# A change to a kernel

A Trainium2 kernel in raw Bass. Each change is traced through the code before it is run; then its result is given, and at the end why.

## The inputs

From the reference program:

~~~python
kernel_name = 'mk_metaformer_d1_conv_nchw512_r4_9ae4a3'
~~~

The reference program's inputs, by name, type and shape:

~~~text
x: float32 [16, 128, 48, 48]
L0_conv_norm_w: float32 [128]
L0_conv_norm_b: float32 [128]
L0_conv_fc1_w: float32 [128, 8]
L0_conv_fc1_b: float32 [8]
L0_conv_fc2_w: float32 [8, 128]
L0_conv_fc2_b: float32 [128]
L0_conv_Win: float32 [4, 32, 64]
L0_conv_conv_w: float32 [4, 32, 1, 3, 3]
L0_conv_conv_b: float32 [4, 32]
L0_conv_Wx: float32 [4, 10, 32]
L0_conv_Wdt: float32 [4, 32, 8]
L0_conv_dt_bias: float32 [4, 32]
L0_conv_A_log: float32 [4, 32, 1]
L0_conv_Dp: float32 [4, 32]
L0_conv_onorm_w: float32 [4, 32]
L0_conv_onorm_b: float32 [4, 32]
L0_conv_Wout: float32 [4, 32, 32]
L0_conv_proj_w: float32 [128, 128]
L0_conv_proj_b: float32 [128]
L0_conv_skip_scale: float32 [1]
L0_ffn_gate_weight: float32 [128, 16]
L0_ffn_w1: float32 [16, 128, 128]
L0_ffn_b1: float32 [16, 128]
L0_ffn_w2: float32 [16, 128, 128]
L0_ffn_b2: float32 [16, 128]
~~~

## The kernel

This version passes the check below. Parts that the changes do not touch are left out, as marked.

~~~python
from contextlib import ExitStack
import concourse.bass as bass
from concourse import mybir
ALU = mybir.AluOpType
ACT = mybir.ActivationFunctionType
AX_X = mybir.AxisListType.X
F32 = mybir.dt.float32
F32R = mybir.dt.float32r
U32 = mybir.dt.uint32
B, C, HH, WW = 16, 128, 48, 48
L = HH * WW
KD = 4
DC = C // KD
E, DFF = 16, 128
CAP = L // E * 2
R1 = C // 16
TH = 3
TL = L // TH
CH = TL // 2
CR = CH // WW
PW = WW + 2
PL = (HH + 2) * PW
SL = HH * PW
QL = L // 4
QH = QL // 2
NT = 6
TT = QL // NT
BG = 128 // E
SOFTPLUS_MAX = 40.0
MATS = ["J128", "CEN128", "CEN32", "J32", "IDENT", "WZ", "WXT", "WDTT", "WB", "WCC", "WOUT", "PROJ", "FC2"]
VECS = ["norm_w", "norm_b", "conv_b", "dt_bias", "A_log", "Dp", "onorm_w", "onorm_b", "proj_b", "fc1_b", "fc2_b",
        "skip", "eps_in", "eps_ln"]
def build_program(nc, x, mats, vecs, fc1, gate, winx, convw, w1, b1, w2, b2, out):
    x2_dram = nc.dram_tensor("x2_dram", (B, C, L), F32).ap()
    xf_parts = [nc.dram_tensor(f"xf_{n}", (B, C, L), F32).ap() for n in ("high", "low")]
    aff_dram = nc.dram_tensor("aff_dram", (B, E, L), F32).ap()
    gates_dram = nc.dram_tensor("gates_dram", (B, E, L), F32).ap()
    gate_parts = [nc.dram_tensor(f"gates_{n}", (B, E, L), F32).ap() for n in ("high", "low")]
    with ExitStack() as keep:
        def sb(name, shape, dt=F32):
            return keep.enter_context(nc.sbuf_tensor(name, shape, dt))
        psum = keep.enter_context(nc.psum_tensor("psum", [128, 8, 512], F32))
        route = Route(sb, keep.enter_context(nc.semaphore("search0")))
        mixer_phase(nc, psum, route, x, mats, vecs, fc1, gate, winx, convw, x2_dram, xf_parts, aff_dram, gates_dram, gate_parts)
        expert_phase(nc, psum, route, w1, w2, b1, b2, x2_dram, xf_parts, aff_dram, gates_dram, gate_parts, out)
def wait(eng, semaphore, value):
    if not isinstance(value, int) or value > 0:
        eng.wait_ge(semaphore, value)
def slot(psum, s):
    return psum[:, 2 * s:2 * s + 2, 0:CH]
def third(t):
    return slice(t * TL, (t + 1) * TL)
def halves(ap):
    return ap.rearrange("p (a n) -> p a n", a=2)
def done(b, t=TH - 1):
    return b * TH + (t + 1)
def in_order(k, image, c):
    if k % 2:
        image = image[:, ::-1, ::-1]
    if k >= 2:
        image = image.rearrange("p h w -> p w h")
    return image[:, c * CR:(c + 1) * CR, :]
class Route:
    BITS = 30
    STEP, INIT = 5, 2
    def __init__(self, sb, steps):
        self.steps = steps
        self.A = sb("affinities", [128, L])
        self.thr, self.cand, self.take, self.bit = (sb(n, [128, 1], U32) for n in ("thr", "cand", "take", "bit"))
        self.cnt = sb("cnt", [128, 1])
    def init(self, v, step):
        v.memset(self.thr[:], 0).then_inc(step, 1)
        v.memset(self.bit[:], 2 ** (self.BITS - 1)).then_inc(step, 1)
    def search(self, v, step, n, reached):
        base = n * self.STEP + self.INIT
        v.wait_ge(step, base)
        v.tensor_tensor(self.cand[:], self.thr[:], self.bit[:], ALU.bitwise_or).then_inc(step, 1)
        v.wait_ge(step, base + 1)
        v.tensor_scalar(reached, self.A[:], self.cand[:].bitcast(F32), 0.0, ALU.is_ge, ALU.add,
                        accum_out=self.cnt[:]).then_inc(step, 1)
        v.wait_ge(step, base + 2)
        v.tensor_scalar(self.take[:], self.cnt[:], float(CAP), self.bit[:], ALU.is_ge, ALU.mult).then_inc(step, 1)
        v.wait_ge(step, base + 3)
        v.tensor_tensor(self.thr[:], self.thr[:], self.take[:], ALU.bitwise_or).then_inc(step, 1)
        v.tensor_scalar(self.bit[:], self.bit[:], 1, None, ALU.logical_shift_right).then_inc(step, 1)
    def gates(self, v, step, stages, W, Q, gated):
        A, cnt, t = self.A[:], self.cnt[:], self.thr[:].bitcast(F32)
        n = self.INIT + self.BITS * self.STEP
        for stage in stages:
            if stage == 0:
                v.wait_ge(step, n)
                v.tensor_scalar(W, A, t, 0.0, ALU.is_gt, ALU.add, accum_out=cnt).then_inc(step, 1)
            elif stage == 1:
                v.wait_ge(step, n + 1)
                v.tensor_scalar(cnt, cnt, -1.0, float(CAP), ALU.mult, ALU.add).then_inc(step, 1)
                v.tensor_scalar(Q, A, t, None, ALU.is_equal).then_inc(step, 1)
            elif stage == 2:
                v.wait_ge(step, n + 3)
                v.tensor_tensor_scan(W, Q, Q, 0.0, ALU.add, ALU.max).then_inc(step, 1)
            elif stage == 3:
                v.wait_ge(step, n + 4)
                v.scalar_tensor_tensor(Q, W, cnt, Q, ALU.is_le, ALU.mult).then_inc(step, 1)
            elif stage == 4:
                v.wait_ge(step, n + 5)
                v.scalar_tensor_tensor(Q, A, t, Q, ALU.is_gt, ALU.add).then_inc(step, 1)
            elif stage == 5:
                v.wait_ge(step, n + 6)
# ... lines 108 to 111 left out
            else:
                v.wait_ge(step, n + 8)
                v.tensor_tensor(self.A[:].bitcast(F32R), W, Q, ALU.subtract).then_inc(gated, 1)
    def store_gates(self, sp, group, W, Q, gates_dram, gate_parts, stored):
        images = slice(group * BG, (group + 1) * BG)
        for dst, src in ((gates_dram, W), (gate_parts[0], Q), (gate_parts[1], self.A[:])):
            sp.dma_start(dst[images].rearrange("b e n -> (b e) n"), src).then_inc(stored, 16)
def mixer_phase(nc, psum, route, x, mats, vecs, fc1, gate, winx, convw, x2_dram, xf_parts, aff_dram, gates_dram,
                gate_parts):
    SEARCH_FROM = 10
    PER = route.BITS // (B - 1 - SEARCH_FROM)
    with ExitStack() as ctx:
        def sb(name, shape):
            return ctx.enter_context(nc.sbuf_tensor(name, shape, F32))
        def sem(name):
            return ctx.enter_context(nc.semaphore(name))
        m_all = sb("m_all", [128, len(MATS), 128])
        M = {n: m_all[:, i, :] for i, n in enumerate(MATS)}
        v_all = sb("v_all", [128, len(VECS)])
        V = {n: v_all[:, i:i + 1] for i, n in enumerate(VECS)}
# ... lines 132 to 141 left out
        X = [sb(f"X{i}", [128, L]) for i in range(2)]
        XS = [sb(f"XS{i}", [128, PL]) for i in range(2)]
        zsum = [sb(f"zsum{i}", [128, TH]) for i in range(2)]
        stack = sb("stack", [96, KD, SL])
        SQ = sb("SQ", [128, L])
        RS = sb("RS", [128, L])
        U = sb("U", [128, L])
        ZS = sb("ZS", [128, L])
        CLXM = sb("CLXM", [128, L])
        DH = sb("DH", [128, L])
        DA = sb("DA", [128, L])
        DU = sb("DU", [128, L])
        G = sb("G", [128, L])
        XF = G
        XF_HIGH, XF_LOW = (buf[:].bitcast(F32R) for buf in (ZS, DU))
        X2 = sb("X2", [128, L])
        se1 = sb("se1", [R1, 1])
        sex = sb("sex", [128, 1])
        s1 = sb("s1", [128, 3])
        LGT = sb("LGT", [128, QL])
# ... lines 162 to 164 left out
        names = ("consts a_loaded gates_ready gates_stored border_zero prep_exp prep_vec prep_mm prep_done x_loaded stacked x2_stored high_stored low_stored aff_stored "
# ... lines 166 to 168 left out
                 "yc_pe sq2 var2_pe ln2 rstd2 yn g "
                 "out_pe xm cen3_pe sq3 var3_pe ln3 rstd3 proj_pe pr x2 "
                 "cen4_pe sq4 var4_pe ln4 rstd4 xf xf_high xf_low "
                 "skipped dpu_pool dpu lg_pe lg_copy lgt_pe lg_max lg_sub lg_exp lg_sum lg_rec aff_ready afft_pe afft").split()
        S = {n: sem("m_" + n) for n in names}
        search = route.steps
        def run(eng, front, mid, tail, gate_of_last=None, begin_search=None):
            def pair(b0, searching, ends=False):
                for par in range(2):
                    b = b0 + par
                    last = ends and par == 1
                    mid(b, par, searching)
                    if not last:
                        front(b + 1, 1 - par)
                    tail(b, par, last, searching)
            front(0, 0)
            pair(0, False)
            if begin_search:
                with eng.Fori(1, SEARCH_FROM // 2) as i:
                    pair(i * 2, False)
                begin_search()
            with eng.Fori(SEARCH_FROM // 2 if begin_search else 1, B // 2 - 1) as i:
                pair(i * 2, True)
            pair(B - 2, True, ends=True)
            if gate_of_last:
                gate_of_last()
        def after_first(b):
            return not (isinstance(b, int) and b == 0)
        block = ctx.enter_context(nc.Block())
        @block.sync
        def _(sp):
            for dst, src in ((m_all[:], mats), (v_all[:], vecs), (fc1s[:], fc1), (gates[:, 0:E], gate),
                             (winxs[:], winx), (convws[:], convw)):
                sp.dma_start(dst, src).then_inc(S["consts"], 16)
            def load(b, par):
                sp.dma_start(X[par][:], x[b]).then_inc(S["x_loaded"], 16)
            def front(b, par):
                wait(sp, S["xs"], done(b))
                wait(sp, S["conv_pe"], b * TH)
                for j in range(3):
                    for k in range(KD):
                        sp.dma_start(stack[DC * j:DC * j + DC, k, :],
                                     XS[par][DC * k:DC * k + DC, j * PW:j * PW + SL]).then_inc(S["stacked"], 16)
            def mid(b, par, searching):
                if not (isinstance(b, int) and b == B - 1):
                    wait(sp, S["x2"], b * TH)
                    load(b + 1, 1 - par)
                if after_first(b):
                    store_affinities(b)
            def tail(b, par, last, searching):
                wait(sp, S["x2"], done(b))
                sp.dma_start(x2_dram[b], X2[:]).then_inc(S["x2_stored"], 16)
                wait(sp, S["xf_high"], done(b))
                sp.dma_start(xf_parts[0][b], ZS[:]).then_inc(S["high_stored"], 16)
                wait(sp, S["xf_low"], done(b))
                sp.dma_start(xf_parts[1][b], DU[:]).then_inc(S["low_stored"], 16)
            def store_affinities(b):
                wait(sp, S["afft"], b)
                for j in range(4):
                    sp.dma_start(aff_dram[b - 1, :, j * QL:(j + 1) * QL],
                                 LGT[32 * j:32 * j + E, :]).then_inc(S["aff_stored"], 16)
            def begin_search():
                wait(sp, S["aff_stored"], 64 * (SEARCH_FROM - 1))
                sp.dma_start(route.A[:], aff_dram[0:BG].rearrange("b e n -> (b e) n")).then_inc(S["a_loaded"], 16)
            load(0, 0)
            def gate_of_last():
                wait(sp, S["gates_ready"], 1)
                route.store_gates(sp, 0, XS[B % 2][:, 0:L], X[B % 2][:], gates_dram, gate_parts, S["gates_stored"])
                store_affinities(B)
            run(sp, front, mid, tail, gate_of_last, begin_search)
            for s in ("x2_stored", "high_stored", "low_stored"):
                wait(sp, S[s], 16 * B)
            wait(sp, S["aff_stored"], 64 * B)
            wait(sp, S["gates_stored"], 16 * 3)
        @block.gpsimd
        def _(pool):
            for i in range(2):
                nc.gpsimd.memset(XS[i][:], 0.0).then_inc(S["border_zero"], 1)
            nc.gpsimd.memset(aff[:], 0.0).then_inc(S["border_zero"], 1)
            nc.gpsimd.memset(gates[:, E:32], 0.0).then_inc(S["border_zero"], 1)
            def front(b, par):
                pass
            def mid(b, par, searching):
                wait(pool, S["low_stored"], b * 16)
                for t in range(TH):
                    wait(pool, S["delta"], done(b, t))
                    wait(pool, S["u"], done(b, t))
                    nc.gpsimd.tensor_tensor(DU[:, third(t)], DH[:, third(t)], U[:, third(t)],
                                            ALU.mult).then_inc(S["du_pool"], 1)
                for t in range(TH - 1):
                    wait(pool, S["hc"], done(b, t))
                    wait(pool, S["skipped"], b * (TH - 1) + (t + 1))
                    nc.gpsimd.tensor_tensor(DU[:, third(t)], DU[:, third(t)], CLXM[:, third(t)],
                                            ALU.add).then_inc(S["dpu_pool"], 1)
            def tail(b, par, last, searching):
                wait(pool, S["yc_pe"], done(b))
                for t in range(TH):
                    wait(pool, S["xf"], done(b, t))
                    wait(pool, S["xf_high"], done(b, t))
                    nc.gpsimd.tensor_tensor(XF_LOW[:, third(t)], XF[:, third(t)], ZS[:, third(t)],
                                            ALU.subtract).then_inc(S["xf_low"], 1)
            run(pool, front, mid, tail)
        @block.scalar
        def _(act):
            def rstd(ln, ps, b, t, out_sem, eps, scale=1.0):
                nc.scalar.activation(halves(RS[:, third(t)]), slot(psum, ps), ACT.Ln, bias=V[eps],
                                     scale=scale).then_inc(S[ln], 1)
                wait(act, S[ln], done(b, t))
                nc.scalar.activation(RS[:, third(t)], RS[:, third(t)], ACT.Exp, scale=-0.5).then_inc(S[out_sem], 1)
# ... lines 278 to 282 left out
            def norm(squares, rstds):
                squares(0)
                squares(1)
                rstds(0)
                squares(2)
                rstds(1)
                rstds(2)
            def front(b, par):
                def squares(t):
                    wait(act, S["cen1_pe"], done(b, t))
                    if after_first(b):
                        wait(act, S["var2_pe"], done(b - 1, t))
                    nc.scalar.activation(halves(SQ[:, third(t)]), slot(psum, 1 + t), ACT.Square).then_inc(S["sq1"], 1)
                def rstds(t):
                    wait(act, S["var1_pe"], done(b, t))
                    if after_first(b):
                        wait(act, S["yn"], done(b - 1, t))
                    rstd("ln1", 0, b, t, "rstd1", "eps_in", 1.0 + 1e-5)
# ... lines 301 to 306 left out
            def copy_logits(b):
                wait(act, S["lg_pe"], b)
                wait(act, S["aff_stored"], (b - 1) * 64)
                nc.scalar.activation(LGT[:].rearrange("p (a n) -> p a n", a=2), psum[:, 4:6, 0:QH],
                                     ACT.Copy).then_inc(S["lg_copy"], 1)
            def exp_logits(b):
                wait(act, S["lg_sub"], b)
                nc.scalar.activation(lg[:], lg[:], ACT.Exp).then_inc(S["lg_exp"], 1)
            def copy_affinities(b):
                wait(act, S["afft_pe"], b)
                nc.scalar.activation(LGT[:].rearrange("p (a n) -> p a n", a=2), psum[:, 4:6, 0:QH],
                                     ACT.Copy).then_inc(S["afft"], 1)
            def mid(b, par, searching):
# ... lines 320 to 338 left out
                def decay(t):
                    wait(act, S["delta"], done(b, t))
                    nc.scalar.activation(DA[:, third(t)], DH[:, third(t)], ACT.Exp, scale=a_neg).then_inc(S["decay"], 1)
                def skipped(t):
                    nc.scalar.activation(CLXM[:, third(t)], U[:, third(t)], ACT.Copy, scale=V["Dp"]).then_inc(S["skipped"], 1)
# ... lines 344 to 358 left out
                def squares(t):
                    if t == 1 and after_first(b):
                        copy_affinities(b)
                    wait(act, S["yc_pe"], done(b, t))
                    nc.scalar.activation(halves(SQ[:, third(t)]), slot(psum, 1 + t), ACT.Square).then_inc(S["sq2"], 1)
                def rstds(t):
                    wait(act, S["var2_pe"], done(b, t))
                    rstd("ln2", 0, b, t, "rstd2", "eps_ln")
                norm(squares, rstds)
            def tail(b, par, last, searching):
                for t in range(TH):
                    wait(act, S["cen3_pe"], done(b, t))
                    wait(act, *((S["var2_pe"], done(b, t)) if last else (S["var1_pe"], done(b + 1, t))))
                    nc.scalar.activation(halves(SQ[:, third(t)]), slot(psum, t), ACT.Square).then_inc(S["sq3"], 1)
                for t in range(TH):
                    wait(act, S["var3_pe"], done(b, t))
                    wait(act, *((S["yn"], done(b, t)) if last else (S["xn"], done(b + 1, t))))
                    rstd("ln3", (3, 0, 1)[t], b, t, "rstd3", "eps_ln")
                def squares(t):
                    wait(act, S["cen4_pe"], done(b, t))
                    wait(act, S["var3_pe"], done(b, t))
                    nc.scalar.activation(halves(SQ[:, third(t)]), slot(psum, 1 + t), ACT.Square).then_inc(S["sq4"], 1)
                def rstds(t):
                    wait(act, S["var4_pe"], done(b, t))
                    wait(act, S["pr"], done(b, t))
                    rstd("ln4", 0, b, t, "rstd4", "eps_ln")
# ... lines 385 to 389 left out
            def gate_of_last():
                copy_logits(B)
                exp_logits(B)
                copy_affinities(B)
            run(act, front, mid, tail, gate_of_last)
        @block.vector
        def _(dve):
            v = nc.vector
            wait(dve, S["consts"], 16 * 6)
            for dx in range(3):
                v.tensor_tensor(wconv[:, :, dx, :], winxs[:], convws[:, :, dx, :], ALU.mult).then_inc(S["prep_vec"], 1)
            v.tensor_scalar(projw[:], M["PROJ"], V["norm_w"], None, ALU.mult).then_inc(S["prep_vec"], 1)
            v.tensor_scalar(fc2_neg, V["fc2_b"], -1.0, None, ALU.mult).then_inc(S["prep_vec"], 1)
            wait(dve, S["prep_exp"], 1)
            v.tensor_scalar(a_neg, a_exp, -1.0, None, ALU.mult).then_inc(S["prep_vec"], 1)
            wait(dve, S["prep_mm"], 3)
            v.tensor_copy(wdelta[:], psum[:, 0, 0:128]).then_inc(S["prep_done"], 1)
            v.tensor_copy(projc[:], psum[:, 2, 0:128]).then_inc(S["prep_done"], 1)
            v.tensor_tensor(proj_c, psum[:, 4, 0:1], V["proj_b"], ALU.add).then_inc(S["prep_done"], 1)
            wait(dve, S["prep_vec"], 6)
            wait(dve, S["prep_done"], 3)
            wait(dve, S["border_zero"], 4)
            def interior(par, t):
                return XS[par][:].rearrange("p (h w) -> p h w", w=PW)[:, 1 + 16 * t:17 + 16 * t, 1:1 + WW]
            def rows(ap):
                return ap.rearrange("p (a h w) -> p a h w", a=2, w=WW)
            def ps_rows(s):
                return slot(psum, s).rearrange("p a (h w) -> p a h w", w=WW)
            def front(b, par):
                for t in range(TH):
                    wait(dve, S["rstd1"], done(b, t))
                    v.scalar_tensor_tensor(interior(par, t).rearrange("p (a h) w -> p a h w", a=2), ps_rows(1 + t),
                                           V["norm_w"], rows(RS[:, third(t)]), ALU.mult, ALU.mult).then_inc(S["xn"], 1)
            def mid(b, par, searching):
# ... lines 424 to 426 left out
                for t in range(TH):
                    wait(dve, S["pre_pe"], done(b, t))
                    v.tensor_scalar(halves(CLXM[:, third(t)]), slot(psum, (3, 0, 1)[t]), V["dt_bias"], SOFTPLUS_MAX,
                                    ALU.add, ALU.min).then_inc(S["clamped"], 1)
                if after_first(b):
                    shift_logits(b)
                wait(dve, S["yc_pe"], b * TH)
                def delta(t):
                    wait(dve, S["sp_ln"], done(b, t))
                    v.scalar_tensor_tensor(halves(DH[:, third(t)]), slot(psum, (3, 0, 1)[t]), V["dt_bias"],
                                           halves(CLXM[:, third(t)]), ALU.add, ALU.max).then_inc(S["delta"], 1)
                def dbu(t):
                    wait(dve, S["bc_pe"], done(b, t))
                    wait(dve, S["du_pool"], done(b, t))
                    v.tensor_tensor(halves(DU[:, third(t)]), halves(DU[:, third(t)]), slot(psum, (3, 0, 1)[t]),
                                    ALU.mult).then_inc(S["dbu"], 1)
                def scan(t):
                    wait(dve, S["decay"], done(b, t))
                    wait(dve, S["dbu"], done(b, t))
                    if t:
                        wait(dve, S["h"], done(b, t - 1))
                    v.tensor_tensor_scan(DH[:, third(t)], DA[:, third(t)], DU[:, third(t)],
                                         DH[:, t * TL - 1:t * TL] if t else 0.0, ALU.mult, ALU.add).then_inc(S["h"], 1)
                def hc(t):
                    wait(dve, S["cc_pe"], done(b, t))
                    wait(dve, S["h"], done(b, t))
                    v.tensor_tensor(halves(DU[:, third(t)]), halves(DH[:, third(t)]), slot(psum, (2, 3, 0)[t]),
                                    ALU.mult).then_inc(S["hc"], 1)
# ... lines 455 to 469 left out
                v.scalar_tensor_tensor(DU[:, third(TH - 1)], U[:, third(TH - 1)], V["Dp"], DU[:, third(TH - 1)],
                                       ALU.mult, ALU.add).then_inc(S["dpu"], 1)
                wait(dve, S["sex_exp"], b + 1)
                wait(dve, S["xm"], b * TH)
                v.tensor_scalar(s1[:, 0:1], sex[:], 1.0, None, ALU.add).then_inc(S["se_add"], 1)
                wait(dve, S["se_add"], b * 2 + 1)
                v.reciprocal(s1[:, 1:2], s1[:, 0:1]).then_inc(S["se_add"], 1)
# ... lines 477 to 480 left out
                for t in range(TH):
# ... lines 482 to 486 left out
                    v.scalar_tensor_tensor(G[:, third(t)], G[:, third(t)], V["onorm_b"], ZS[:, third(t)],
                                           ALU.add, ALU.mult).then_inc(S["g"], 1)
                if searching:
                    find_gates(b, par, range(3, 4))
            def tail(b, par, last, searching):
# ... lines 492 to 500 left out
                for t in range(TH):
# ... lines 502 to 506 left out
                    v.scalar_tensor_tensor(X2[:, third(t)], X2[:, third(t)], proj_c, X[par][:, third(t)],
                                           ALU.add, ALU.add).then_inc(S["x2"], 1)
                if searching:
                    find_gates(b, par, range(5, PER + 2 * (isinstance(b, int) and b == B - 1)))
                wait(dve, S["out_pe"], done(b))
                for t in range(TH):
                    wait(dve, S["rstd4"], done(b, t))
                    v.tensor_tensor(halves(XF[:, third(t)]), slot(psum, 1 + t), halves(RS[:, third(t)]),
                                    ALU.mult).then_inc(S["xf"], 1)
            def banks(ap):
                return ap.rearrange("p (a i) j -> p a (i j)", a=2)
            def shift_logits(b):
                wait(dve, S["lgt_pe"], b)
                lp = psum[0:TT, 4:6, 0:NT // 2 * 128].rearrange("p a (g e) -> p a g e", e=32)[:, :, :, 0:E]
                v.tensor_reduce(banks(lgst[:, 0]), lp, AX_X, ALU.max).then_inc(S["lg_max"], 1)
                wait(dve, S["lg_max"], b)
                v.tensor_tensor(lg[:].rearrange("p (a i) j e -> p a (i j) e", a=2), lp,
                                banks(lgst[:, 0]).unsqueeze(3).to_broadcast([TT, 2, NT * 2, E]),
                                ALU.subtract).then_inc(S["lg_sub"], 1)
            def affinities(b):
                wait(dve, S["lg_exp"], b)
                v.tensor_reduce(lgst[:, 1], lg[:], AX_X, ALU.add).then_inc(S["lg_sum"], 1)
                wait(dve, S["lg_sum"], b)
                v.reciprocal(lgst[:, 2], lgst[:, 1]).then_inc(S["lg_rec"], 1)
                wait(dve, S["lg_rec"], b)
                wait(dve, S["afft_pe"], b - 1)
                v.tensor_tensor(aff[:, :, :, 0:E], lg[:], lgst[:, 2].unsqueeze(3).to_broadcast([TT, NT, 4, E]),
                                ALU.mult).then_inc(S["aff_ready"], 1)
            def begin_search():
                route.init(v, search)
                wait(dve, S["a_loaded"], 16)
            def find_gates(b, par, stages):
                if isinstance(b, int) and b == B - 1:
                    route.gates(v, search, stages, XS[1 - par][:, 0:L], X[1 - par][:], S["gates_ready"])
                else:
                    for n in stages:
                        route.search(v, search, (b - SEARCH_FROM) * PER + n, DA[:])
            def gate_of_last():
                shift_logits(B)
                affinities(B)
            run(dve, front, mid, tail, gate_of_last, begin_search)
        @block.tensor
        def _(pe):
            mm = nc.tensor.matmul
            def full(s, w, src, t):
                for a in range(2):
                    last = mm(psum[:, 2 * s + a, 0:CH], w, src[:, t * TL + a * CH:t * TL + (a + 1) * CH],
                              start=True, stop=True)
                return last
# ... lines 556 to 562 left out
            def norm(centre, variance):
                centre(0)
                centre(1)
                variance(0)
                centre(2)
                variance(1)
                variance(2)
            def front(b, par):
                wait(pe, S["x_loaded"], b * 16 + 16)
                def centre(t):
                    if after_first(b):
                        wait(pe, S["yn"], done(b - 1, t))
                    full(1 + t, M["CEN128"], X[par], t).then_inc(S["cen1_pe"], 1)
                def variance(t):
                    wait(pe, S["sq1"], done(b, t))
                    if t:
                        wait(pe, S["ln1"], done(b, t - 1))
                    elif after_first(b):
                        wait(pe, S["ln2"], done(b - 1))
                    full(0, M["J128"], SQ, t).then_inc(S["var1_pe"], 1)
                norm(centre, variance)
            def logits(b):
                wait(pe, S["xf"], b * TH)
                for a in range(2):
                    for j in range(4):
                        at = j * QL + a * QH
                        last = mm(psum[32 * j:32 * j + 32, 4 + a, 0:QH], gates[:], XF[:, at:at + QH], start=True, stop=True)
                last.then_inc(S["lg_pe"], 1)
            def transpose_logits(b):
                wait(pe, S["lg_copy"], b)
                for n in range(NT):
                    bank, col = 4 + n // 3, n % 3 * 128
                    last = nc.tensor.transpose(psum[0:TT, bank, col:col + 128], LGT[:, n * TT:(n + 1) * TT], M["IDENT"])
                last.then_inc(S["lgt_pe"], 1)
            def transpose_affinities(b):
                wait(pe, S["aff_ready"], b)
                for n in range(NT):
                    bank, col = 4 + n // 3, n % 3 * TT
                    last = nc.tensor.transpose(psum[:, bank, col:col + TT], aff[:, n].rearrange("p j e -> p (j e)"),
                                               M["IDENT"][0:TT, 0:TT])
                last.then_inc(S["afft_pe"], 1)
            def mid(b, par, searching):
# ... lines 605 to 641 left out
                def spread_b(t):
                    wait(pe, S["delta"], done(b, t))
                    full((3, 0, 1)[t], M["WB"], U, t).then_inc(S["bc_pe"], 1)
                def spread_c(t):
                    if t == 0:
                        wait(pe, S["sex_exp"], b + 1)
                    else:
                        wait(pe, S["dbu"], done(b, t - 1))
                    full((2, 3, 0)[t], M["WCC"], U, t).then_inc(S["cc_pe"], 1)
# ... lines 651 to 658 left out
                def centre(t):
                    if t == 0:
                        wait(pe, S["dbu"], done(b))
                    if t == 1 and after_first(b):
                        transpose_affinities(b)
                        wait(pe, S["afft"], b)
                    if t < TH - 1:
                        wait(pe, S["dpu_pool"], b * (TH - 1) + (t + 1))
                    else:
                        wait(pe, S["dpu"], b + 1)
                    full(1 + t, M["CEN32"], DU, t).then_inc(S["yc_pe"], 1)
                def variance(t):
                    wait(pe, S["sq2"], done(b, t))
                    if t == 0:
                        wait(pe, S["hc"], done(b))
                    else:
                        wait(pe, S["ln2"], done(b, t - 1))
                    full(0, M["J32"], SQ, t).then_inc(S["var2_pe"], 1)
                norm(centre, variance)
            def tail(b, par, last_image, searching):
                wait(pe, S["g"], done(b))
                for t in range(TH):
                    wait(pe, *((S["yn"], done(b, t)) if last_image else (S["xn"], done(b + 1, t))))
                    for a in range(2):
                        for k in range(KD):
                            seq = G[:].rearrange("p (h w) -> p h w", w=WW)
                            last = mm(psum[32 * k:32 * k + 32, 2 * (1 + t) + a, 0:CH], M["WOUT"][:, 32 * k:32 * k + 32],
                                      in_order(k, seq, 2 * t + a), start=True, stop=True)
                    last.then_inc(S["out_pe"], 1)
                wait(pe, *((S["ln2"], done(b)) if last_image else (S["ln1"], done(b + 1))))
                for t in range(TH):
                    wait(pe, S["xm"], done(b, t))
                    full(t, M["CEN128"], CLXM, t).then_inc(S["cen3_pe"], 1)
                for t in range(TH):
                    wait(pe, S["sq3"], done(b, t))
                    full((3, 0, 1)[t], M["J128"], SQ, t).then_inc(S["var3_pe"], 1)
                for t in range(TH):
                    if t:
                        wait(pe, S["ln3"], done(b, t - 1))
                    full((2, 3, 0)[t], projc[:], CLXM, t).then_inc(S["proj_pe"], 1)
                def centre(t):
                    if t == 0:
                        wait(pe, S["ln3"], done(b))
                    wait(pe, S["x2"], done(b, t))
                    full(1 + t, M["CEN128"], X2, t).then_inc(S["cen4_pe"], 1)
                def variance(t):
                    wait(pe, S["sq4"], done(b, t))
                    if t == 0:
                        wait(pe, S["pr"], done(b))
                    else:
                        wait(pe, S["ln4"], done(b, t - 1))
                    full(0, M["J128"], SQ, t).then_inc(S["var4_pe"], 1)
                norm(centre, variance)
            def gate_of_last():
                logits(B)
                transpose_logits(B)
                wait(pe, S["lg_sub"], B)
                transpose_affinities(B)
            run(pe, front, mid, tail, gate_of_last)
def expert_phase(nc, psum, route, w1, w2, b1, b2, x2_dram, xf_parts, aff_dram, gates_dram, gate_parts, out):
    P = B // 2
    TP = 2 * TH
    UN = TP * E
    GROUP_P = BG // 2
    SEARCHED = 3
    PER = Route.BITS // SEARCHED
    LAG_PARTS = 1
    LAG_OUT = 3
    LAG_FIN = 4
    NH, NGB = 4, 4
    LOADS = 7
    R3 = 64 + E
    with ExitStack() as ctx:
        def sb(name, shape, dt=F32):
            return ctx.enter_context(nc.sbuf_tensor(name, shape, dt))
        def sem(name):
            return ctx.enter_context(nc.semaphore(name))
        w1p = [sb(f"w1p{i}", [128, E, DFF], F32R) for i in range(2)]
        w2p = [sb(f"w2p{i}", [128, E, C], F32R) for i in range(2)]
        b1s = sb("b1s", [128, E])
        b2s = sb("b2s", [R3, C])
        b2p = sb("b2p", [R3, C], F32R)
        W, Q = sb("W", [128, L]), sb("Q", [128, L])
        XFP = [[sb(f"xfp{t}_{i}", [128, TL], F32R) for i in range(2)] for t in range(TH)]
        X2 = [sb(f"x2{t}", [128, TL]) for t in range(TH)]
        GRP = [sb(f"grp{t}", [R3, TL], F32R) for t in range(TH)]
        GQ = [sb(f"gq{t}", [128, E // 4, TL]) for t in range(TH)]
        Hd_all = sb("hd_all", [128, NH, TL])
        Hd = [Hd_all[:, i, :] for i in range(NH)]
        HP = [[sb(f"hp{i}_{j}", [128, TL], F32R) for j in range(2)] for i in range(NH)]
        GB_all = sb("gb_all", [128, NGB, TL])
        GB = [GB_all[:, i, :] for i in range(NGB)]
        whole = [m[:].rearrange("p a n -> p (a n)")[:, 0:E * 128].rearrange("p (e n) -> p e n", e=E)
                 for m in (Hd_all, GB_all)]
        loaded, stored = [sem(f"e_loaded{t}") for t in range(TH)], [sem(f"e_stored{t}") for t in range(TH)]
        pool_turn = sem("e_pool_turn")
        w_loaded = [sem(f"e_w_loaded{n}") for n in range(2)]
        b_loaded, w_high, w_low, zeros, b2_high, b2_low = (
            sem("e_" + n) for n in ("b_loaded", "w_high", "w_low", "zeros", "b2_high", "b2_low"))
        a_loaded, gates_ready, gates_stored = sem("e_a_loaded"), sem("e_gates_ready"), sem("e_gates_stored")
        search1 = sem("e_search1")
        layer1, gelu, gates_spread, gated, high, low, layer2, fin = (
            sem("e_" + n) for n in ("layer1", "gelu", "gates_spread", "gated", "high", "low", "layer2", "fin"))
        block = ctx.enter_context(nc.Block())
        def units(eng, step, lag):
            for u in range(UN):
                step(0, u, False)
            with eng.Fori(1, P) as p:
                for u in range(UN):
                    step(p, u, False)
            for u in range(lag):
                step(P, u, True)
        def behind(p, u, lag):
            if u >= lag:
                return not (isinstance(p, int) and p == P), p, u - lag
            return not (isinstance(p, int) and p == 0), p - 1, u - lag + UN
        def thirds(p, th):
            return p * TP + (th + 1)
        def inputs(p, th):
            return (p * 2 + (th // TH + 1)) * (16 * LOADS)
        @block.sync
        def _(sp):
            def load(p, th):
                t, b = th % TH, p * 2 + th // TH
                for part, src in zip(XFP[t], xf_parts):
                    sp.dma_start(part[:].bitcast(F32), src[b, :, third(t)]).then_inc(loaded[t], 16)
                sp.dma_start(GQ[t][0:97:32, :, :],
                             gates_dram[b, :, third(t)].rearrange("(q j) n -> q j n", q=4)).then_inc(loaded[t], 16)
                for row, n in ((0, 0), (32, 0), (64, 1)):
                    sp.dma_start(GRP[t][row:row + E, :].bitcast(F32), gate_parts[n][b, :, third(t)]).then_inc(loaded[t], 16)
                sp.dma_start(X2[t][:], x2_dram[b, :, third(t)]).then_inc(loaded[t], 16)
            def store(p, th):
                t, b = th % TH, p * 2 + th // TH
                sp.wait_ge(fin, thirds(p, th))
                sp.dma_start(out[b, :, third(t)], X2[t][:]).then_inc(stored[t], 16)
                sp.wait_ge(stored[t], (b + 1) * 16)
            def pairs(first, end):
                with sp.Fori(first, end) as p:
                    for th in range(TP):
                        store(p, th - TH)
                        load(p, th)
            sp.dma_start(whole[0], w1).then_inc(w_loaded[0], 16)
            sp.dma_start(whole[1], w2).then_inc(w_loaded[1], 16)
            sp.dma_start(b1s[:], b1).then_inc(b_loaded, 16)
            sp.wait_ge(zeros, 1 + TH)
            for row in (0, 32, 64):
                sp.dma_start(b2s[row:row + E, :], b2).then_inc(b_loaded, 16)
            for t in range(TH):
                load(0, t)
            sp.dma_start(route.A[:], aff_dram[BG:B].rearrange("b e n -> (b e) n")).then_inc(a_loaded, 16)
            for t in range(TH):
                store(0, t)
                load(0, t + TH)
            pairs(1, GROUP_P)
            sp.wait_ge(gates_ready, 1)
            route.store_gates(sp, 1, W[:], Q[:], gates_dram, gate_parts, gates_stored)
            sp.wait_ge(gates_stored, 16 * 3)
            pairs(GROUP_P, P)
            for t in range(TH):
                store(P, t - TH)
        @block.gpsimd
        def _(pool):
            def step(p, u, late):
                th, e = divmod(u, E)
                if e == 0:
                    pool.wait_ge(loaded[th % TH], inputs(p, th))
                wait(pool, gated, p * UN + (u - NGB + 1))
                wait(pool, gates_spread, p * UN + u)
                pool.sem_inc(pool_turn, 1)
                q, j = divmod(e, 4)
                nc.gpsimd.partition_broadcast(GB[u % NGB], GQ[th % TH][32 * q:32 * q + 1, j, :]).then_inc(gates_spread, 1)
            pool.wait_ge(w_high, 2)
            nc.gpsimd.tensor_tensor(w2p[1][:], whole[1], w2p[0][:].bitcast(F32), ALU.subtract).then_inc(w_low, 1)
            pool.wait_ge(w_low, 2)
            units(pool, step, 0)
        @block.tensor
        def _(pe):
            def product(s, weights, parts, before=False, close=True):
                passes = [(0, 0), (0, 1), (1, 0)]
                for n, (i, j) in enumerate(passes):
                    for a in range(2):
                        last = nc.tensor.matmul(psum[:, 2 * s + a, 0:CH], weights[i], parts[j][:, a * CH:(a + 1) * CH],
                                                start=(n == 0 and not before), stop=(n == 2 and close))
                return last
            def step(p, u, late):
                if not late:
                    th, e = divmod(u, E)
                    if e == 0:
                        pe.wait_ge(loaded[th % TH], inputs(p, th))
                    wait(pe, gelu, p * UN + (u - 1))
                    product(u % 2, [w[:, e, :] for w in w1p], XFP[th % TH]).then_inc(layer1, 1)
                there, p, u = behind(p, u, LAG_OUT)
                if not there:
                    return
                th, e = divmod(u, E)
                s = 2 + th % 2
                if e == 0:
                    wait(pe, fin, thirds(p, th - 2))
                    for a in range(2):
                        nc.tensor.matmul(psum[:, 2 * s + a, 0:CH], b2p[:], GRP[th % TH][:, a * CH:(a + 1) * CH],
                                         start=True, stop=False)
                pe.wait_ge(low, p * UN + (u + 1))
                product(s, [w[:, e, :] for w in w2p], HP[u % NH], before=True, close=(e == E - 1)).then_inc(layer2, 1)
            pe.wait_ge(w_low, 2)
            pe.wait_ge(b2_low, 1)
            units(pe, step, LAG_OUT)
        @block.scalar
        def _(act):
            def step(p, u, late):
                if not late:
                    e = u % E
                    act.wait_ge(layer1, p * UN + (u + 1))
                    wait(act, low, p * UN + (u - NH + 1))
                    nc.scalar.activation(halves(Hd[u % NH]), slot(psum, u % 2), ACT.Gelu_apprx_tanh,
                                         bias=b1s[:, e:e + 1]).then_inc(gelu, 1)
                there, p, u = behind(p, u, LAG_PARTS)
                if not there:
                    return
                act.wait_ge(gated, p * UN + (u + 1))
                wait(act, layer2, p * UN + (u - NH + 1))
                nc.scalar.activation(HP[u % NH][0][:], Hd[u % NH], ACT.Copy).then_inc(high, 1)
            for n, parts in enumerate((w1p, w2p)):
                act.wait_ge(w_loaded[n], 16)
                nc.scalar.activation(parts[0][:], whole[n], ACT.Copy).then_inc(w_high, 1)
            act.wait_ge(b_loaded, 64)
            nc.scalar.activation(b2p[:], b2s[:], ACT.Copy).then_inc(b2_high, 1)
            act.wait_ge(w_low, 2)
            units(act, step, LAG_PARTS)
        @block.vector
        def _(dve):
            v = nc.vector
            def step(p0, u0, late):
                there, p, u = behind(p0, u0, LAG_FIN)
                if there and u % E == E - 1:
                    th = u // E
                    t = th % TH
                    dve.wait_ge(layer2, p * UN + (u + 1))
                    dve.wait_ge(loaded[t], inputs(p, th))
                    v.tensor_tensor(halves(X2[t][:]), slot(psum, 2 + th % 2), halves(X2[t][:]), ALU.add).then_inc(fin, 1)
                if not late:
                    dve.wait_ge(gelu, p0 * UN + (u0 + 1))
                    dve.wait_ge(gates_spread, p0 * UN + (u0 + 1))
                    v.tensor_tensor(Hd[u0 % NH], Hd[u0 % NH], GB[u0 % NGB], ALU.mult).then_inc(gated, 1)
                there, p, u = behind(p0, u0, LAG_PARTS)
                if there:
                    dve.wait_ge(high, p * UN + (u + 1))
                    v.tensor_tensor(HP[u % NH][1][:], Hd[u % NH], HP[u % NH][0][:].bitcast(F32),
                                    ALU.subtract).then_inc(low, 1)
            def pair(p, searching=False, gates=False):
                for u in range(UN):
                    step(p, u, False)
                    n, at = divmod(u, UN // PER)
                    if searching and at == 4 and n < PER:
                        route.search(v, search1, p * PER + n, Q[:])
                    if gates and at == 4 and n < 8:
                        route.gates(v, search1, [n], W[:], Q[:], gates_ready)
            for g in GRP:
                v.memset(g[:].bitcast(F32), 0.0).then_inc(zeros, 1)
            v.memset(b2s[:], 0.0).then_inc(zeros, 1)
            route.init(v, search1)
            dve.wait_ge(w_high, 1)
            v.tensor_tensor(w1p[1][:], whole[0], w1p[0][:].bitcast(F32), ALU.subtract).then_inc(w_low, 1)
            dve.wait_ge(b2_high, 1)
            rows = slice(32, 32 + E)
            v.tensor_tensor(b2p[rows, :], b2s[rows, :], b2p[rows, :].bitcast(F32), ALU.subtract).then_inc(b2_low, 1)
            dve.wait_ge(w_low, 2)
            dve.wait_ge(a_loaded, 16)
            pair(0, searching=True)
            with dve.Fori(1, SEARCHED) as p:
                pair(p, searching=True)
            pair(SEARCHED, gates=True)
            with dve.Fori(SEARCHED + 1, P) as p:
                pair(p)
            for u in range(LAG_FIN):
                step(P, u, True)
def kernel(**inputs):
    import numpy as np
    import concourse.bacc as bacc
    from concourse.bass_utils import run_bass_kernel_spmd as run
    w = {n: np.asarray(a) for n, a in inputs.items()}
    p = {n.removeprefix("L0_conv_"): a for n, a in w.items() if n.startswith("L0_conv_")}
    f = {n.removeprefix("L0_ffn_"): a for n, a in w.items() if n.startswith("L0_ffn_")}
    f32 = np.float32
    def blocks(of, rows=DC, cols=DC):
        m = np.zeros((128, 128), f32)
        for k in range(KD):
            m[k * rows:(k + 1) * rows, k * cols:(k + 1) * cols] = of(k)
        return m
# ... lines 947 to 954 left out
    m["WDTT"] = blocks(lambda k: p["Wdt"][k].T, 8, DC)
    m["WB"] = blocks(lambda k: np.broadcast_to(p["Wx"][k, 8][:, None], (DC, DC)))
    m["WCC"] = blocks(lambda k: np.broadcast_to(p["Wx"][k, 9][:, None], (DC, DC)))
    m["WOUT"] = blocks(lambda k: p["Wout"][k])
    m["PROJ"] = p["proj_w"]
    m["FC2"][:R1] = p["fc2_w"]
    vecs = np.zeros((128, len(VECS)), f32)
    for i, n in enumerate(VECS):
        if n == "skip":
            vecs[:, i] = p["skip_scale"][0]
        elif n == "eps_in":
            vecs[:, i] = 1e-5 * 1e-6
        elif n == "eps_ln":
            vecs[:, i] = 1e-5
        else:
            flat = p[n].reshape(-1)
            vecs[:len(flat), i] = flat
    winx = np.tile(p["Win"][:, :, :DC].transpose(1, 0, 2), (3, 1, 1))
    taps = p["conv_w"][:, :, 0].transpose(2, 0, 3, 1)
    convw = np.repeat(taps, DC, axis=0)
    arrays = {
        "x": w["x"].reshape(B, C, L),
        "mats": np.stack([m[n] for n in MATS], axis=1),
        "vecs": vecs,
        "fc1": p["fc1_w"],
        "gate": f["gate_weight"],
        "winx": winx,
        "convw": convw,
        "w1": f["w1"].transpose(1, 0, 2),
        "b1": f["b1"].T,
        "w2": f["w2"].transpose(1, 0, 2),
        "b2": f["b2"],
    }
    arrays = {n: np.ascontiguousarray(a) for n, a in arrays.items()}
    nc = bacc.Bacc("TRN2", target_bir_lowering=False, num_devices=1)
    args = [nc.dram_tensor("in_" + n, a.shape, mybir.dt.from_np(a.dtype), kind="ExternalInput").ap()
            for n, a in arrays.items()]
    out = nc.dram_tensor("out", (B, C, L), F32, kind="ExternalOutput").ap()
# ... lines 993 to 996 left out
~~~

## The check

Each version is built for the chip and then run in the instruction-level simulator with its race detector on. The run must end, and the outputs must be finite and agree with the reference within bounds. A version can fail by a data race, a semaphore race, a deadlock, NaN or inf, wrong values, a read of memory that it has not written, or a refusal by the build. The simulator fills memory that was never written with NaN and refuses most reads of bytes that still belong to an earlier tile.

## Change 1, to the kernel above

~~~diff
--- before.py
+++ after.py
@@ -31,7 +31,6 @@
 VECS = ["norm_w", "norm_b", "conv_b", "dt_bias", "A_log", "Dp", "onorm_w", "onorm_b", "proj_b", "fc1_b", "fc2_b",
         "skip", "eps_in", "eps_ln"]
 def build_program(nc, x, mats, vecs, fc1, gate, winx, convw, w1, b1, w2, b2, out):
-    x2_dram = nc.dram_tensor("x2_dram", (B, C, L), F32).ap()
     xf_parts = [nc.dram_tensor(f"xf_{n}", (B, C, L), F32).ap() for n in ("high", "low")]
     aff_dram = nc.dram_tensor("aff_dram", (B, E, L), F32).ap()
     gates_dram = nc.dram_tensor("gates_dram", (B, E, L), F32).ap()
@@ -41,8 +40,8 @@
             return keep.enter_context(nc.sbuf_tensor(name, shape, dt))
         psum = keep.enter_context(nc.psum_tensor("psum", [128, 8, 512], F32))
         route = Route(sb, keep.enter_context(nc.semaphore("search0")))
-        mixer_phase(nc, psum, route, x, mats, vecs, fc1, gate, winx, convw, x2_dram, xf_parts, aff_dram, gates_dram, gate_parts)
-        expert_phase(nc, psum, route, w1, w2, b1, b2, x2_dram, xf_parts, aff_dram, gates_dram, gate_parts, out)
+        mixer_phase(nc, psum, route, x, mats, vecs, fc1, gate, winx, convw, out, xf_parts, aff_dram, gates_dram, gate_parts)
+        expert_phase(nc, psum, route, w1, w2, b1, b2, xf_parts, aff_dram, gates_dram, gate_parts, out)
 def wait(eng, semaphore, value):
     if not isinstance(value, int) or value > 0:
         eng.wait_ge(semaphore, value)
@@ -715,7 +714,7 @@
                 wait(pe, S["lg_sub"], B)
                 transpose_affinities(B)
             run(pe, front, mid, tail, gate_of_last)
-def expert_phase(nc, psum, route, w1, w2, b1, b2, x2_dram, xf_parts, aff_dram, gates_dram, gate_parts, out):
+def expert_phase(nc, psum, route, w1, w2, b1, b2, xf_parts, aff_dram, gates_dram, gate_parts, out):
     P = B // 2
     TP = 2 * TH
     UN = TP * E
@@ -725,8 +724,9 @@
     LAG_PARTS = 1
     LAG_OUT = 3
     LAG_FIN = 4
+    LAG_STORE = 6
     NH, NGB = 4, 4
-    LOADS = 7
+    LOADS = 6
     R3 = 64 + E
     with ExitStack() as ctx:
         def sb(name, shape, dt=F32):
@@ -740,7 +740,9 @@
         b2p = sb("b2p", [R3, C], F32R)
         W, Q = sb("W", [128, L]), sb("Q", [128, L])
         XFP = [[sb(f"xfp{t}_{i}", [128, TL], F32R) for i in range(2)] for t in range(TH)]
-        X2 = [sb(f"x2{t}", [128, TL]) for t in range(TH)]
+        YS = [sb(f"ys{t}", [128, TL]) for t in range(TH)]
+        rows_of = sb("rows_of", [128, B, TH], U32)
+        out_rows = out.rearrange("b c (t n) -> (b c t) n", t=TH)
         GRP = [sb(f"grp{t}", [R3, TL], F32R) for t in range(TH)]
         GQ = [sb(f"gq{t}", [128, E // 4, TL]) for t in range(TH)]
         Hd_all = sb("hd_all", [128, NH, TL])
@@ -757,6 +759,7 @@
             sem("e_" + n) for n in ("b_loaded", "w_high", "w_low", "zeros", "b2_high", "b2_low"))
         a_loaded, gates_ready, gates_stored = sem("e_a_loaded"), sem("e_gates_ready"), sem("e_gates_stored")
         search1 = sem("e_search1")
+        rows_ready, described = sem("e_rows_ready"), sem("e_described")
         layer1, gelu, gates_spread, gated, high, low, layer2, fin = (
             sem("e_" + n) for n in ("layer1", "gelu", "gates_spread", "gated", "high", "low", "layer2", "fin"))
         block = ctx.enter_context(nc.Block())
@@ -786,16 +789,12 @@
                              gates_dram[b, :, third(t)].rearrange("(q j) n -> q j n", q=4)).then_inc(loaded[t], 16)
                 for row, n in ((0, 0), (32, 0), (64, 1)):
                     sp.dma_start(GRP[t][row:row + E, :].bitcast(F32), gate_parts[n][b, :, third(t)]).then_inc(loaded[t], 16)
-                sp.dma_start(X2[t][:], x2_dram[b, :, third(t)]).then_inc(loaded[t], 16)
-            def store(p, th):
-                t, b = th % TH, p * 2 + th // TH
+            def freed(p, th):
                 sp.wait_ge(fin, thirds(p, th))
-                sp.dma_start(out[b, :, third(t)], X2[t][:]).then_inc(stored[t], 16)
-                sp.wait_ge(stored[t], (b + 1) * 16)
             def pairs(first, end):
                 with sp.Fori(first, end) as p:
                     for th in range(TP):
-                        store(p, th - TH)
+                        freed(p, th - TH)
                         load(p, th)
             sp.dma_start(whole[0], w1).then_inc(w_loaded[0], 16)
             sp.dma_start(whole[1], w2).then_inc(w_loaded[1], 16)
@@ -807,7 +806,7 @@
                 load(0, t)
             sp.dma_start(route.A[:], aff_dram[BG:B].rearrange("b e n -> (b e) n")).then_inc(a_loaded, 16)
             for t in range(TH):
-                store(0, t)
+                freed(0, t)
                 load(0, t + TH)
             pairs(1, GROUP_P)
             sp.wait_ge(gates_ready, 1)
@@ -815,10 +814,17 @@
             sp.wait_ge(gates_stored, 16 * 3)
             pairs(GROUP_P, P)
             for t in range(TH):
-                store(P, t - TH)
+                sp.wait_ge(stored[t], B * 16)
         @block.gpsimd
         def _(pool):
-            def step(p, u, late):
+            def add_to_out(p, th, spread):
+                t, b = th % TH, p * 2 + th // TH
+                pool.wait_ge(gates_spread, spread)
+                pool.wait_ge(fin, thirds(p, th))
+                nc.gpsimd.indirect_dma_start(out_rows, bass.IndirectOffsetOnAxis(rows_of[:, b, t:t + 1], 0), YS[t][:], None,
+                                             compute_op=ALU.add, engine_sem=described).then_inc(stored[t], 16)
+                pool.wait_ge(described, thirds(p, th))
+            def step(p, u):
                 th, e = divmod(u, E)
                 if e == 0:
                     pool.wait_ge(loaded[th % TH], inputs(p, th))
@@ -827,10 +833,19 @@
                 pool.sem_inc(pool_turn, 1)
                 q, j = divmod(e, 4)
                 nc.gpsimd.partition_broadcast(GB[u % NGB], GQ[th % TH][32 * q:32 * q + 1, j, :]).then_inc(gates_spread, 1)
+                spread = p * UN + u + 1
+                there, p, u = behind(p, u, LAG_STORE)
+                if there and u % E == E - 1:
+                    add_to_out(p, u // E, spread)
+            nc.gpsimd.iota(rows_of[:], [[C * TH, B], [1, TH]], base=0, channel_multiplier=TH).then_inc(rows_ready, 1)
+            pool.wait_ge(rows_ready, 1)
             pool.wait_ge(w_high, 2)
             nc.gpsimd.tensor_tensor(w2p[1][:], whole[1], w2p[0][:].bitcast(F32), ALU.subtract).then_inc(w_low, 1)
             pool.wait_ge(w_low, 2)
-            units(pool, step, 0)
+            for p in range(P):
+                for u in range(UN):
+                    step(p, u)
+            add_to_out(P - 1, TP - 1, P * UN)
         @block.tensor
         def _(pe):
             def product(s, weights, parts, before=False, close=True):
@@ -893,8 +908,8 @@
                     th = u // E
                     t = th % TH
                     dve.wait_ge(layer2, p * UN + (u + 1))
-                    dve.wait_ge(loaded[t], inputs(p, th))
-                    v.tensor_tensor(halves(X2[t][:]), slot(psum, 2 + th % 2), halves(X2[t][:]), ALU.add).then_inc(fin, 1)
+                    wait(dve, stored[t], (p * 2 + th // TH) * 16)
+                    v.tensor_copy(halves(YS[t][:]), slot(psum, 2 + th % 2)).then_inc(fin, 1)
                 if not late:
                     dve.wait_ge(gelu, p0 * UN + (u0 + 1))
                     dve.wait_ge(gates_spread, p0 * UN + (u0 + 1))
~~~

### Trace

1. The diff, hunk by hunk.
- Hunks 1 and 2: `x2_dram` is removed; `mixer_phase` receives `out` in its place, and `expert_phase` loses the argument.
- Constants: `LAG_STORE = 6` is added, and `LOADS` goes from 7 to 6, which changes `inputs` and the waits on `loaded[t]`.
- Buffers: `X2[t]` becomes `YS[t]` [128, 768]; `rows_of` [128, 16, 3] U32 and the view `out_rows` [6144, 768] are new.
- Semaphores `rows_ready` and `described` are new.
- SP: the `X2` load and the store go; `freed` keeps only the `fin` wait; the end waits for `stored[t]` at 256.
- Pool: `add_to_out` issues an accumulating indirect DMA from `YS[t]` into `out`; an `iota` fills `rows_of`; Python loops replace `units`.
- DVE: the add becomes a copy from PSUM slot `2 + th % 2` to `YS[t]`, waiting on `stored[t]` instead of `loaded[t]`.

2. Who writes `out` before the accumulate reads it? The mixer's line `sp.dma_start(x2_dram[b], X2[:]).then_inc(S["x2_stored"], 16)` now targets `out[b]` whole, for b = 0 to 15. SP ends the first block with `wait(sp, S[s], 16 * B)` for `x2_stored`, so all 16 images have landed before SP leaves the mixer. Pool's first accumulate waits on `fin >= 1`. That follows `layer2`, which follows PE's wait on `loaded[0]`, raised by SP's expert loads issued after that final wait. The chain orders the mixer's write before the add. The printed mixer lines name `x2_dram` in no other access.

3. Does `LOADS = 6` match? `load` now issues 2 `XFP` parts, 1 `GQ` and 3 `GRP` DMAs, six in all, or 96 per call. `inputs(0, 0)` = 96, `inputs(0, 3)` = 192, and `inputs(7, 5)` = 16 × 96 = 1536, which equals 16 loads of `loaded[2]`. The counts agree.

4. Can a partial count meet `loaded[t]`? The next load of third t issues only after `freed`, that is after `fin` for the previous use. That `fin` follows PE's wait on the full previous count, so one batch per semaphore is in flight.

5. The removed `store` carried two waits, `fin` and `stored[t]`. The `stored` wait guarded `X2[t]` against reloading, and that load is gone. The reload of `XFP`, `GQ` and `GRP` needs their readers finished. `fin` for third th follows `layer2` of unit 16·th + 15, hence every earlier PE matmul on `XFP` and `GRP`; the Trainium skill, "TensorE: Matmul & The Clock Gate", states that matmuls end in program order. `GQ` readers are the broadcasts, which raise `gates_spread` before `gated`, `low` and `layer2`. In `pairs`, p = 1, th = 0 gives `thirds(1, -3)` = 4, the `fin` of third 3, which last used t = 0. That is the right predecessor.

6. Are the indices right? The row of `out_rows` for (b, c, t) is (128·b + c)·3 + t = 384·b + 3c + t. The `iota` pattern `[[C * TH, B], [1, TH]]` with `channel_multiplier=TH` gives 384·b + t + 3·partition, the same value. The largest is 5760 + 2 + 381 = 6143, the last of 6144 rows. Within one DMA the 128 indices step by 3 and are unique, which the Trainium skill, "DMA: Bandwidth & Descriptors", requires of a scatter. That page also ties accumulation and indirect DMA to the GpSimd queue, and warns against other accesses to the same bytes; each (b, t) owns distinct rows and is added once. `pool.wait_ge(rows_ready, 1)` orders the `iota` before any read of `rows_of`.

7. When does `add_to_out` fire? With lag 6, `u % E == 15` holds at step u = 21 for third 0 (spread 22), then at 37, 53, 69 and 85 for thirds 1 to 4. Third 5 of pair p fires at step u = 5 of pair p + 1, as u − 6 + 96 = 95. For p = 0 and u < 6 `there` is false. The last third comes from `add_to_out(7, 5, 768)`. The total is 48 DMAs, 16 per t, so `stored[t]` ends at 256, the value SP waits for. `thirds` runs 1 to 48 in issue order, matching `described` if `engine_sem` adds 1 per DMA. The Trainium skill does not say what `engine_sem` adds; the waits are lower bounds met by any increment of at least 1 per DMA.

8. Does Pool's wait on `fin` close a cycle? Take third 0. Pool blocks after broadcasting unit 21, with `gates_spread` = 22. DVE copies third 0 at its step u0 = 19 and needs `layer2 >= 16`. PE issues that at step 18, needing `gelu >= 17` and `low >= 16`. `low` for unit 15 comes at DVE step 16, after `gated` for unit 16, which needs `gates_spread >= 17`. Pool has supplied that. Pool's own step 21 needs `gated >= 18`, from DVE step 17, before the copy. No cycle forms. The same offsets hold at the pair boundary, and at the end, where all 768 broadcasts precede the wait on `fin >= 48`.

9. Is `YS[t]` safe both ways? The DMA reads it after `fin >= thirds(p, th)`, which the copy itself raises. The next copy into `YS[t]` for image b waits `stored[t] >= 16·b`. For third 3 (b = 1, t = 0), DVE at step 67 waits for 16, raised by the DMA issued at Pool step 21, long before. For b = 15 the wait is 240. For b = 0 with an integer p, `wait` skips the zero, and p = −1 is excluded by `there`. Inside `Fori` the value is an expression, and p ≥ 1 at loop entry gives p − 1 ≥ 0.

10. Can two DMAs share `stored[t]` in flight? The DMA for image b + 1 needs `fin` of a copy that itself waited for `stored[t] >= 16·(b + 1)`. So each increment follows the wait on the previous full value, and only one DMA per semaphore is outstanding.

11. PSUM: the copy reads banks 4–5 or 6–7 after `layer2`, and PE's reuse still waits on `thirds(p, th - 2)`. The shapes `halves(YS[t][:])` and `slot` are both [128, 2, 384], F32.

12. Pool neighbours: before the DMA, `gates_spread >= spread` confirms that the preceding broadcast is complete, and `described` holds the next broadcast until the descriptors are issued. The dropped `units` had lag 0, so no late step is lost. The search on DVE and SP's wait on `gates_ready` at pair 3 depend on no new semaphore. SP loads third 24 after the gates are stored; Pool has by then issued the adds up to third 22, and DVE's `stored` waits reach only back to third 20 for third 23.

13. Space grows by 16 × 3 × 4 = 192 bytes per partition for `rows_of`; `YS` equals `X2` in size. Two semaphores are added. The value is x2 + y as before, since `YS` holds the expert sum and `out` holds x2. The end of `kernel` is left out, so the handling of `out` there is not traced.

14. Forecast. Counts, indices, ordering and progress all close on printed lines. The riskiest new access is the accumulating scatter from `YS[t]` into `out`. It is closed on the SBUF side by `pool.wait_ge(fin, thirds(p, th))` and `wait(dve, stored[t], ...)`, and on the DRAM side by the mixer's final `x2_stored` wait. The remaining exposure is a refusal of the indirect DMA's arguments, which no printed line shows. The version should pass.

Verdict before the run: it passes the check (chance of passing: 70 in 100).

### Result

The version failed with a data race.

~~~text
RaceCondition: Serialization hazard (Pool instruction with Q7 core 2 reading SBUF partitions 32-47 then Pool instruction with Q7 core 0 reading SBUF partitions 32-47): the earlier instruction completes at semaphore $187 >= 16 and engine Pool has only waited for $187 >= 0 when the current instruction issues; two Q7 cores both reading, or both writing, the same 16 SBUF partitions at the same time can corrupt data and hang the Pool engine (seen on trn2 hardware). Make the Pool engine wait for the earlier instruction's completion before it issues the current one.
Earlier instruction:
I-5129 :  PL DMACopy out=[dt.float32@out_set:[[768, 6144], [1, 768]]] in=[dt.float32@ys0_set:[[768, 128], [1, 768]], dt.uint32@rows_of_set:[[48, 128], [1, 1]], R[Pool_last_index_5127]] queue=qPoolDynamic mode=Copy oob_is_err=True cce_op=AluOpType.add single_packet=False ant_dge_precooked=False  update:S[e_stored0]+=16 update:S[e_described]++1
Current instruction:
I-5134 :  PL PartitionBroadcast out=[dt.float32@gb_all_set+1536:[[3072, 128], [1, 768]]] in=[dt.float32@gq1_set+99840:[[3072, 1], [1, 768]]] isa_opcode=240 verify=True op_name=PartitionBroadcast _channels=128  update:S[e_gates_spread]++1
~~~

## Trying a fix

The earlier instruction, I-5129, is the accumulating DMA of third 0: it reads `ys0` and `rows_of` and adds 16 to `e_stored0`, the likely `$187 >= 16`. The current one, I-5134, is a broadcast. Its source offset 99840 is 32·3072 + 1536, so partition 32, q = 1, j = 2, e = 6 of `gq1`: unit 22, the first after unit 21, where the lag fires the DMA. By the message, Pool core 2 reads partitions 32-47 for the DMA and core 0 reads them for the broadcast. `pool.wait_ge(described, thirds(p, th))` does not cover this: the message asks for completion, and Pool has waited for 0 of 16. One repair is to make Pool itself wait for `stored[t]`. The end of `add_to_out` serves all 48 DMAs, each of which has this gap; the waits before the DMA and after the `iota` already cover their predecessors.

~~~diff
--- before.py
+++ after.py
@@ -825,4 +825,5 @@
                                              compute_op=ALU.add, engine_sem=described).then_inc(stored[t], 16)
                 pool.wait_ge(described, thirds(p, th))
+                pool.wait_ge(stored[t], (b + 1) * 16)
             def step(p, u):
                 th, e = divmod(u, E)
~~~

Third t of image b is DMA number b + 1 on `stored[t]`, so the count is exact, from 16 to 256. Its source is ready before issue and its completion needs no later broadcast, so the wait closes no cycle. It also keeps adds into `out` from overlapping, which matters if the detector takes all 6144 rows as each DMA's output. The remaining risk is a separate fault that this race stopped from showing, such as one in the values of the accumulate. Chance of passing: 86 in 100.

The patched version passed the check.

The pass confirms that a wait on `stored[t]` closes the race; the patched version was not run on a chip. It cures the fault and gives up the overlap of each add with the next broadcast. Whether the `described` wait is still needed was not tested. "all 48 DMAs, each of which has this gap" is one too many: no broadcast follows `add_to_out(P - 1, TP - 1, P * UN)`, so 47 have it.

## Why change 1 failed

The rule comes from the message: two Pool instructions of which different Q7 cores both read, or both write, the same 16 SBUF partitions need a wait for the earlier one's completion between them. The broadcast's source starts at partition 32, and a Pool compute instruction counts the cores from the operand's start partition, so core 0 reads partitions 32-47, which core 2 reads for the DMA. Before the change each broadcast after the first followed another broadcast, ordered by `wait(pool, gates_spread, p * UN + u)`. On trn2 such an overlap has been seen to corrupt data and hang the engine, as the message says.

The trace in hindsight. Step 12 reached the pair and closed it wrongly: "`described` holds the next broadcast until the descriptors are issued". Step 7 had asked only what `engine_sem` adds (1, as the message confirms), not whether it marks completion. The code showed the gap: `add_to_out` waits for the previous broadcast's `then_inc` semaphore before the DMA, but after it Pool does not wait on `stored[t]`, which the patched version adds. Step 14 then held that ordering closes on printed lines, which is false for this pair, and named only a build refusal as exposure.

Step 12 also overstates "Pool has by then issued the adds up to third 22". The load of third 24 follows `fin >= 22`, raised at DVE unit 355, which assures only third 20 (unit 341). Third 22 (unit 373) is the last add possible without that load; no deadlock follows.

To carry over. When an indirect DMA is inserted on the Pool queue next to a `partition_broadcast`, check whether different Q7 cores read, or write, the same 16 SBUF partitions in the two. Where they do, Pool must know the DMA's full completion, by a wait from which it follows or an explicit `pool.drain()`, before it issues that broadcast, even if both only read those partitions. A wait on an `engine_sem` semaphore did not count as completion here.
